# A change to a kernel

A Trainium2 kernel in raw Bass. Each change is traced through the code before it is run; then its result is given, and at the end why.

## The inputs

The reference program's inputs, by name, type and shape:

~~~text
x: float32 [1250, 512]
src: int32 [40000]
dst: int32 [40000]
edge_weight1: float32 [40000, 1]
L0_gnn_eps: float32 [4]
L0_gnn_We: float32 [4, 1, 512]
L0_gnn_be: float32 [4, 512]
L0_gnn_W1: float32 [4, 512, 512]
L0_gnn_b1: float32 [4, 512]
L0_gnn_gamma: float32 [4, 512]
L0_gnn_beta: float32 [4, 512]
L0_gnn_W2: float32 [4, 512, 512]
L0_gnn_b2: float32 [4, 512]
~~~

## The kernel

This version passes the check below. Parts that the changes do not touch are left out, as marked.

~~~python
import numpy as np
import concourse.bass as bass
from concourse import mybir
from contextlib import ExitStack
def gnn_layers(nc, x_pad, src_t, dst_t, w_t, We, be, W1, W2, b2, vectors, eps, out):
    fp32 = mybir.dt.float32
    bf16 = mybir.dt.bfloat16
    i32 = mybir.dt.int32
    ALU = mybir.AluOpType
    ACT = mybir.ActivationFunctionType
    P = 128
    L, D, _ = W1.shape
    C = D // P
    N = out.shape[0]
    BLOCKS = x_pad.shape[0] // P
    T_PAD = src_t.shape[1]
    EDGES = 32 * N
    WIN, RUN, MARGIN = 64, 8, 16
    PAIR = 2 * RUN
    STEP = 2 * PAIR
    T = -(-EDGES // P)
    LAST = T - (BLOCKS - 1) * STEP
    assert T_PAD == BLOCKS * STEP and STEP * P == P * EDGES // N
    QUADS = STEP // 4
    EPS = 1e-05
    TAIL = N - (BLOCKS - 1) * P + MARGIN
    WARM = 4
    GAP = 4
    GUARD = 2 * P
    PLACED = WIN + 2 * MARGIN
    table = nc.dram_tensor("node_table", (N, D), fp32, kind="Internal").ap()
    def quads_of(tiles, pair, sizes, split=RUN):
        ends = np.cumsum(sizes)
        return [[(pair * PAIR + 4 * q + k, pair * PAIR + j, int(j >= split))
                 for k, j in enumerate(tiles[end - size:end])]
                for q, (size, end) in enumerate(zip(sizes, ends))]
    alternating = [k // 2 + RUN * (k % 2) for k in range(PAIR)]
    FULL = quads_of(alternating, 0, [4] * 4) + quads_of(alternating, 1, [4] * 4)
    SHORT = LAST - PAIR
    SPLIT = (SHORT + 1) // 2
    short = [k // 2 + SPLIT * (k % 2) for k in range(SHORT)]
    FINAL = quads_of(alternating, 0, [4] * 4) + quads_of(short, 1, [SHORT - 6, 2, 2, 2], SPLIT)
    def tiles_of(quads, h):
        tiles = [t for q in quads[4 * h:4 * h + 4] for t in q]
        windows = [[t for t in tiles if t[2] == win] for win in (0, 1)]
        return tiles, [w[0] for w in windows], [w[-1] for w in windows]
    ctx = ExitStack()
    with ctx:
        def sb(name, shape, dt=fp32):
            return ctx.enter_context(nc.sbuf_tensor(name, shape, dt))
        def sem(name):
            return ctx.enter_context(nc.semaphore(name))
        rows = sb("rows", [P, STEP, D])
        onehot = sb("onehot", [P, 2, PAIR, WIN])
        x_now = sb("x_now", [P, BLOCKS, D])
        x_in = sb("x_in", [P, BLOCKS, D])
        hT = sb("hT", [P, C, GUARD - MARGIN + BLOCKS * P])
        W1_sb = sb("W1_sb", [P, C, D])
        W2_sb = sb("W2_sb", [P, C, D])
        b2_bc = sb("b2_bc", [P, D])
        be_bc = sb("be_bc", [P, D])
        We_bc = sb("We_bc", [P, D])
# ... lines 63 to 69 left out
        rest = sb("rest", [P, T_PAD])
        w_parts = sb("w_parts", [P, T_PAD + STEP, 3], bf16)
        w_parts_cur = sb("w_parts_cur", [P, STEP, 3], bf16)
        onehot_bf = sb("onehot_bf", [P, 2, PAIR, WIN], bf16)
        negw_all = sb("negw_all", [P, T_PAD])
        row_all = sb("row_all", [P, T_PAD])
        local_all = sb("local_all", [P, T_PAD])
        starts = sb("starts", [P, T_PAD])
        outside = sb("outside", [P, T_PAD])
        src_cur = sb("src_cur", [P, STEP], i32)
        negw_cur = sb("negw_cur", [P, STEP])
        cols = sb("cols", [P, 2 * P])
        part = sb("part", [P, 1])
        upper = sb("upper", [P, 1])
        target = sb("target", [P, 1])
# ... lines 85 to 87 left out
        node = sb("node", [P, BLOCKS])
# ... lines 89 to 116 left out
        def pb(name, shape):
            return ctx.enter_context(nc.psum_tensor(name, shape, fp32))
# ... lines 119 to 122 left out
        y_ps = [pb(f"y_ps{b}", [P, D]) for b in range(3)]
        x_loaded = [sem(f"x_loaded{k}") for k in range(BLOCKS // 2)]
# ... lines 125 to 135 left out
        w_summed = [sem(f"w_summed{h}") for h in range(2)]
        w_cleared = sem("w_cleared")
        negw_ready = sem("negw_ready")
        w_parts_ready = sem("w_parts_ready")
        w_copied = sem("w_copied")
        bad_counted = sem("bad_counted")
        bad_summed = sem("bad_summed")
        w_placed = sem("w_placed")
        w_sum_ready = sem("w_sum_ready")
        x_copied = sem("x_copied")
        flag_ready = sem("flag_ready")
        We_ready = sem("We_ready")
        staged = sem("staged")
        table_written = sem("table_written")
        params_free = sem("params_free")
        params_loaded = sem("params_loaded")
        cols_ready = sem("cols_ready")
        landed = [sem(f"landed{q}") for q in range(QUADS)]
        v_ready = [sem(f"v_ready{q}") for q in range(QUADS)]
        quad_summed = [sem(f"quad_summed{q}") for q in range(QUADS)]
        onehot_ready = sem("onehot_ready")
        pair_copied = [sem(f"pair_copied{h}") for h in range(2)]
        carry_cleared = sem("carry_cleared")
        carry_copied = sem("carry_copied")
# ... lines 160 to 162 left out
        block_summed = sem("block_summed")
        uT_copied = sem("uT_copied")
        h_summed = sem("h_summed")
# ... lines 166 to 174 left out
        bn_ready = sem("bn_ready")
# ... lines 176 to 190 left out
        slow_u = sem("slow_u")
        waited = sem("waited")
        def y_stage(b):
            return rows[:, b, :]
        def table_stage(b):
            return rows[:, STEP // 2 + b, :]
        def last_h(c):
            return h_ps[:, 0, :] if c == 0 else y_ps[c - 1][:, 0:P]
        SLOW_SUMS = 8
        def real_rows(b):
            lo = MARGIN if b == 0 else 0
            hi = TAIL if b == BLOCKS - 1 else P
            cuts = [lo, hi] if hi % 16 == 0 else [lo, hi - hi % 16, hi]
            return [(a, z, b * P - MARGIN + a) for a, z in zip(cuts, cuts[1:])]
        WRITES = 16 * sum(len(real_rows(b)) for b in range(BLOCKS))
        PARAMS = 16 * 7
        def landed_count(q, l, i):
            return 16 * (4 * (BLOCKS - 1) + len(FINAL[q])) * l + 64 * i
        ORDER = [BLOCKS - 1] + list(range(BLOCKS - 1))
        FEW = 2
        GROUPS = [slice(0, FEW), slice(FEW, C)]
        AHEAD = 3
        HR_ORDER = [(m, c) for g in GROUPS for m in range(AHEAD) for c in range(C)[g]]
        HR_ORDER += [(m, c) for m in range(AHEAD, BLOCKS) for c in range(C)]
        def wait_alone(engine, semaphore, value):
            engine.wait_ge(semaphore, value)
            engine.sem_inc(waited, 1)
        x_order = [BLOCKS // 2 - 1] + list(range(BLOCKS // 2 - 1))
        block = ctx.enter_context(nc.Block())
        @block.sync
        def _(sp):
            sp.dma_start(dst_all[:, :], dst_t).then_inc(dst_loaded, 16)
            sp.dma_start(be_bc[:, :], be[0:1, :].to_broadcast([P, D])).then_inc(be_loaded, 16)
            x_blocks = x_pad.rearrange("(b p) d -> p b d", p=P)
            for k in x_order:
                sp.dma_start(x_in[:, 2 * k:2 * k + 2, :], x_blocks[:, 2 * k:2 * k + 2, :]).then_inc(x_loaded[k], 16)
            def write_table(l):
                for k, b in enumerate(ORDER):
                    sp.wait_ge(staged, BLOCKS * l + k + 1)
                    for a, z, n in real_rows(b):
                        sp.dma_start(table[n:n + z - a, :], rows[a:z, STEP // 2 + b, :]).then_inc(table_written, 16)
            write_table(0)
            with sp.Fori(0, L) as l:
                wait_alone(sp, params_free, 3 * l + 3)
                sp.dma_start(eps_cur[:, :], eps[bass.ds(l, 1), :].to_broadcast([P, 1])).then_inc(params_loaded, 16)
                sp.dma_start(vec[:, :, :], vectors[bass.ds(l, 1), :, :, :].rearrange("o p v c -> p (o v) c")).then_inc(params_loaded, 16)
                sp.dma_start(W1_sb[:, :, :], W1[bass.ds(l, 1), :, :].rearrange("o (c p) d -> p (o c) d", p=P)).then_inc(params_loaded, 16)
                sp.dma_start(W2_sb[:, :, :], W2[bass.ds(l, 1), :, :].rearrange("o (c p) d -> p (o c) d", p=P)).then_inc(params_loaded, 16)
                sp.dma_start(b2_bc[:, :], b2[bass.ds(l, 1), :].to_broadcast([P, D])).then_inc(params_loaded, 16)
                sp.dma_start(be_bc[:, :], be[bass.ds(l + 1, 1), :].to_broadcast([P, D])).then_inc(params_loaded, 16)
                sp.dma_start(We_bc[:, :], We[bass.ds(l + 1, 1), :].to_broadcast([P, D])).then_inc(params_loaded, 16)
                with sp.If(l == L - 1):
                    for k, b in enumerate(ORDER):
                        sp.wait_ge(ln_ready, k + 1)
                        for a, z, n in real_rows(b):
                            sp.dma_start(out[n:n + z - a, :], rows[a:z, b, :]).then_inc(out_written, 16)
                with sp.Else():
                    write_table(l + 1)
                sp.nop()
            sp.wait_ge(table_written, L * WRITES)
            sp.wait_ge(out_written, WRITES)
        @block.gpsimd
        def _(pool):
# ... lines 254 to 259 left out
            nc.gpsimd.iota(starts[:, :], [[WIN // 2, T_PAD // RUN], [0, RUN]], base=0, channel_multiplier=0,
                           allow_small_or_imprecise_dtypes=True).then_inc(iotas, 1)
            pool.wait_ge(iotas, 1)
            first = T - SHORT + SPLIT
            nc.gpsimd.iota(starts[:, first:T], [[0, T - first]], base=(T - SHORT) // RUN * (WIN // 2) + WIN // 2,
                           channel_multiplier=0, allow_small_or_imprecise_dtypes=True).then_inc(iotas, 1)
            nc.gpsimd.memset(hT[:, :, 0:GUARD], 0.0)
            nc.gpsimd.memset(carry[:, :], 0.0).then_inc(cleared, 1)
            def gather(quads, l, i):
                for q, quad in enumerate(quads):
                    if q % 4 == 0:
                        pool.wait_ge(cols_ready, 2 * BLOCKS * l + 2 * i + q // 4 + 1)
                    wait_alone(pool, quad_summed[q], BLOCKS * l + i + 1)
                    for slot, tile, _ in quad:
                        nc.gpsimd.indirect_dma_start(
                            rows[:, slot, :], None, table[:, :],
                            bass.IndirectOffsetOnAxis(src_cur[:, tile:tile + 1], 0)).then_inc(landed[q], 16)
            pool.wait_ge(flag_ready, 1)
            slow = pool.value_load(flag[0:1, 0:1], min_val=0, max_val=1)
            with pool.Fori(0, L) as l:
                pool.wait_ge(table_written, WRITES * (l + 1))
                wait_alone(pool, x_updated, BLOCKS * l + 1)
                with pool.If(slow == 0):
                    with pool.Fori(0, BLOCKS - 1) as i:
                        gather(FULL, l, i)
                    gather(FINAL, l, BLOCKS - 1)
                with pool.Else():
                    with pool.Fori(0, T) as t:
                        wait_alone(pool, slow_cols, T * l + t + 1)
                        nc.gpsimd.indirect_dma_start(
                            rows[:, 0, :], None, table[:, :],
                            bass.IndirectOffsetOnAxis(src_one[:, 0:1], 0)).then_inc(slow_landed, 16)
                pool.nop()
        @block.scalar
        def _(act):
            act.dma_start(w_all[:, :], w_t).then_inc(w_loaded, 16)
            act.dma_start(src_all[:, :], src_t).then_inc(src_loaded, 16)
            act.dma_start(We_bc[:, :], We[0:1, :].to_broadcast([P, D])).then_inc(We_loaded, 16)
            def move_parts(step, h):
                nc.scalar.copy(w_parts_cur[:, h * PAIR:(h + 1) * PAIR, :],
                               w_parts[:, bass.ds(STEP * step + h * PAIR, PAIR), :]).then_inc(w_cols_ready[h], 1)
            act.wait_ge(We_loaded, 16)
            nc.scalar.copy(We_ps[:, :], We_bc[:, :]).then_inc(We_ready, 1)
            def move_cols(step, h):
                nc.scalar.copy(src_cur[:, h * PAIR:(h + 1) * PAIR], src_all[:, bass.ds(STEP * step + h * PAIR, PAIR)])
                nc.scalar.copy(negw_cur[:, h * PAIR:(h + 1) * PAIR],
                               negw_all[:, bass.ds(STEP * step + h * PAIR, PAIR)]).then_inc(cols_ready, 1)
            act.wait_ge(src_loaded, 16)
            act.wait_ge(negw_ready, 1)
# ... lines 309 to 313 left out
            with act.Fori(0, BLOCKS) as i:
                for h in range(2):
                    act.wait_ge(w_summed[h], i + 2)
                    nc.scalar.mul(pair_w[:, h, bass.ds(i + 1, 1), :].rearrange("p o k -> p (o k)"),
                                  y_ps[h][:, 0:3], -1.0).then_inc(w_copied, 1)
                    move_parts(i + 1, h)
            for k, loaded in enumerate(x_loaded):
                act.wait_ge(loaded, 16)
                nc.scalar.copy(x_now[:, 2 * k:2 * k + 2, :], x_in[:, 2 * k:2 * k + 2, :]).then_inc(x_copied, 1)
            act.wait_ge(x_copied, len(x_loaded))
            act.wait_ge(w_placed, 1)
            nc.scalar.activation(w_sum[:, :], y_ps[2][:, 0:BLOCKS], ACT.Copy, scale=ok[:, 0:1]).then_inc(w_sum_ready, 1)
            act.wait_ge(w_sum_ready, 1)
            def scale_u(n, i):
                act.wait_ge(block_summed, n + 1)
                nc.scalar.copy(w_sum_cur[:, :], w_sum[:, bass.ds(i, 1)])
                nc.scalar.activation(u[:, :], x_now[:, bass.ds(i, 1), :].rearrange("p o d -> p (o d)"),
                                     ACT.Identity, scale=eps1[:, 0:1]).then_inc(u_scaled, 1)
            def copy_pair(h, n, summed, value):
                act.wait_ge(block_summed, n + 1)
                act.wait_ge(summed, value)
                nc.scalar.copy(pair_sb[:, h, :], pair_ps[h][:, :]).then_inc(pair_copied[h], 1)
            def finish_block(n, i):
                act.wait_ge(block_summed, n + 2)
                act.wait_ge(h_summed, n + 1)
                nc.scalar.copy(uT[:, :, :], uT_ps[:, :, :]).then_inc(uT_copied, 1)
            def finish_h(n, i):
                act.wait_ge(h_summed, n + 2)
                for c in range(C):
                    last = nc.scalar.activation(
                        hT[:, c:c + 1, bass.ds(P * i + GUARD - MARGIN, P)].rearrange("p o n -> p (o n)"),
                        h_ps[:, c, :], ACT.Identity, bias=vec[:, 0, c:c + 1])
                last.then_inc(h_copied, 1)
            act.wait_ge(flag_ready, 1)
            slow = act.value_load(flag[0:1, 0:1], min_val=0, max_val=1)
            with act.Fori(0, L) as l:
# ... lines 350 to 352 left out
                with act.If(slow == 0):
                    with act.Fori(0, BLOCKS - 1) as i:
                        n = BLOCKS * l + i
                        scale_u(n, i)
                        act.wait_ge(v_ready[3], BLOCKS * l + i + 1)
                        move_cols(i + 1, 0)
                        copy_pair(0, n, quad_summed[3], BLOCKS * l + i + 2)
                        act.wait_ge(v_ready[7], BLOCKS * l + i + 1)
                        move_cols(i + 1, 1)
                        copy_pair(1, n, quad_summed[7], BLOCKS * l + i + 2)
                        finish_block(n, i)
                        nc.scalar.copy(carry[3 * P // 4:P, :], pair_sb[3 * P // 4:P, 1, :]).then_inc(carry_copied, 1)
                        finish_h(n, i)
                    i = BLOCKS - 1
# ... lines 367 to 384 left out
                def std_of(g):
                    f = GROUPS[g]
                    act.wait_ge(var_ready, C * l + f.stop)
                    nc.scalar.activation(std[:, f], mv[:, f, 1], ACT.Sqrt, bias=eps_col[:, 0:1]).then_inc(std_ready, 1)
                def bn_relu(b, c):
                    at = GUARD - MARGIN + P * b
                    nc.scalar.activation(hT[:, c, at:at + P], hT[:, c, at:at + P], ACT.Relu,
                                         bias=bn_bias[:, c:c + 1], scale=bn_scale[:, c:c + 1]).then_inc(hr_ready, 1)
                std_of(0)
                act.wait_ge(bn_ready, 2 * l + 1)
                for k, (m, c) in enumerate(HR_ORDER):
# ... lines 396 to 399 left out
                    bn_relu(ORDER[m], c)
                nc.scalar.copy(We_ps[:, :], We_bc[:, :]).then_inc(We_ready, 1)
                move_cols(0, 0)
                move_cols(0, 1)
# ... lines 404 to 407 left out
                                             bias=eps_col[:, 0:1]).then_inc(ln_std_ready, 1)
                with act.Else():
                    for k, b in enumerate(ORDER):
                        act.wait_ge(y_added, BLOCKS * l + k + 1)
                        nc.scalar.activation(x_now[:, b, :], y_stage(b), ACT.Relu,
                                             scale=mask[:, b:b + 1]).then_inc(x_updated, 1)
                    wait_alone(act, x_updated, BLOCKS * (l + 1) + 1)
                act.sem_inc(params_free, 1)
        @block.vector
        def _(dve):
            done = [0]
            def then_wait(ins):
                done[0] += 1
                ins.then_inc(prep, 1)
                dve.wait_ge(prep, done[0])
            nc.vector.memset(ones[:, :], 1.0)
            nc.vector.memset(eps_col[:, :], EPS)
            nc.vector.memset(pair_w[:, :, 0:1, :], 0.0)
            nc.vector.memset(w_parts[:, T_PAD:, :], 0.0)
            for s in w_summed + quad_summed + pair_copied + [carry_copied, block_summed, uT_copied, h_summed,
                                                             h_copied, slow_done, x_updated]:
                dve.sem_inc(s, 1)
            dve.wait_ge(dst_loaded, 16)
            then_wait(nc.vector.tensor_scalar(row_all[:, :], dst_all[:, :], float(MARGIN), None, ALU.add))
            dve.wait_ge(iotas, 2)
            then_wait(nc.vector.tensor_tensor(local_all[:, :], row_all[:, :], starts[:, :], ALU.subtract))
            then_wait(nc.vector.tensor_scalar(outside[:, :], local_all[:, :], 0.0, None, ALU.is_lt))
            nc.vector.scalar_tensor_tensor(outside[:, :], local_all[:, :], float(WIN - 1), outside[:, :],
                                           ALU.is_gt, ALU.add, accum_out=bad[:, :]).then_inc(bad_counted, 1)
            dve.wait_ge(bad_summed, 1)
            then_wait(nc.vector.tensor_scalar(ok[:, :], y_ps[2][:, BLOCKS:BLOCKS + 1], 0.0, None, ALU.is_equal))
            nc.vector.tensor_scalar(flag[:, :], ok[0:1, 0:1], 0.0, None, ALU.is_equal).then_inc(flag_ready, 1)
            def make_onehot(i, h, to, ready, tiles=PAIR):
                nc.vector.tensor_tensor(
                    to[:, h, 0:tiles, :], cols[:, 0:WIN].unsqueeze(1).to_broadcast([P, tiles, WIN]),
                    local_all[:, bass.ds(STEP * i + h * PAIR, tiles)].unsqueeze(2).to_broadcast([P, tiles, WIN]),
                    ALU.is_equal).then_inc(ready, 1)
            dve.wait_ge(be_loaded, 16)
            for b in ORDER:
                dve.wait_ge(x_loaded[b // 2], 16)
                nc.vector.tensor_tensor(table_stage(b), x_in[:, b, :], be_bc[:, :], ALU.add).then_inc(staged, 1)
            dve.wait_ge(w_loaded, 16)
            then_wait(nc.vector.tensor_scalar(negw_all[:, :], w_all[:, :], -1.0, None, ALU.mult))
            dve.sem_inc(negw_ready, 1)
            left = negw_all
            for k in range(3):
                then_wait(nc.vector.tensor_copy(w_parts[:, 0:T_PAD, k], left[:, :]))
                if k < 2:
                    then_wait(nc.vector.tensor_tensor(rest[:, :], left[:, :], w_parts[:, 0:T_PAD, k], ALU.subtract))
                    left = rest
            dve.sem_inc(w_parts_ready, 1)
            nc.vector.tensor_scalar(ident[:, :], cols[:, 0:P], part[:, 0:1], None, ALU.is_equal)
            nc.vector.tensor_scalar(mask_lo[:, :], node[:, :], 0.0, None, ALU.is_ge)
            then_wait(nc.vector.tensor_scalar(upper[:, :], part[:, :], float(WIN), -float(WIN - 2 * MARGIN),
                                              ALU.is_ge, ALU.mult))
            nc.vector.scalar_tensor_tensor(mask[:, :], node[:, :], float(N), mask_lo[:, :], ALU.is_lt, ALU.mult)
            then_wait(nc.vector.scalar_tensor_tensor(target[:, :], part[:, :], float(WIN), upper[:, :],
                                                     ALU.add, ALU.add))
            nc.vector.tensor_scalar(place[:, :], cols[:, :], target[:, 0:1], None,
                                    ALU.is_equal).then_inc(masks_ready, 1)
            dve.wait_ge(staged, BLOCKS)
            dve.wait_ge(We_ready, 1)
            dve.sem_inc(params_free, 3)
            with dve.Fori(0, BLOCKS) as i:
                for h in range(2):
                    dve.wait_ge(w_summed[h], i + 1)
                    make_onehot(i, h, onehot_bf, w_onehot_ready[h])
            def messages(quads, q, l, i):
                quad = quads[q]
                dve.wait_ge(landed[q], landed_count(q, l, i) + 16 * len(quad))
                for slot, tile, _ in quad:
                    last = nc.vector.scalar_tensor_tensor(rows[:, slot, :], We_ps[:, :], negw_cur[:, tile:tile + 1],
                                                          rows[:, slot, :], ALU.mult, ALU.max)
                last.then_inc(v_ready[q], 1)
            def finish_u(n, ready):
                dve.wait_ge(u_scaled, n + 1)
                return nc.vector.scalar_tensor_tensor(u[:, :], We_ps[:, :], w_sum_cur[:, 0:1], u[:, :],
                                                      ALU.mult, ALU.add).then_inc(ready, 1)
            def block_stats(n, i):
                dve.wait_ge(h_copied, n + 1)
                for c in range(C):
                    last = nc.vector.bn_stats(stats[:, c, bass.ds(i, 1), :].rearrange("p o s -> p (o s)"),
                                              hT[:, c:c + 1, bass.ds(P * i, P)].rearrange("p o n -> p (o n)"))
                return last
            def late_stats(slot, a, z):
                for c in range(C):
                    last = nc.vector.bn_stats(stats[:, c, slot, :], hT[:, c, a:z])
                return last
            def mean_and_variance(l, c):
                wait_alone(dve, stats_done, C * l + c + 1)
                nc.vector.bn_aggr(mv[:, c, :], stats[:, c, 2:BLOCKS + 2, :].rearrange("p s k -> p (s k)"),
                                  ).then_inc(var_ready, 1)
            def bn_scales(l, g):
                f = GROUPS[g]
                dve.wait_ge(std_ready, 2 * l + g + 1)
                nc.vector.reciprocal(rstd[:, f], std[:, f]).then_inc(bn_chain, 1)
                dve.wait_ge(bn_chain, 3 * (2 * l + g) + 1)
                dve.wait_ge(params_loaded, PARAMS * (l + 1))
                nc.vector.tensor_tensor(bn_scale[:, f], rstd[:, f], vec[:, 1, f], ALU.mult).then_inc(bn_chain, 1)
                dve.wait_ge(bn_chain, 3 * (2 * l + g) + 2)
                nc.vector.tensor_tensor(bn_shift[:, f], mv[:, f, 0], bn_scale[:, f], ALU.mult).then_inc(bn_chain, 1)
                dve.wait_ge(bn_chain, 3 * (2 * l + g) + 3)
                nc.vector.tensor_tensor(bn_bias[:, f], vec[:, 2, f], bn_shift[:, f], ALU.subtract).then_inc(bn_ready, 1)
            def edge_step(quads, l, i):
                n = BLOCKS * l + i
                for h in range(2):
                    dve.wait_ge(quad_summed[4 * h + 3], BLOCKS * l + i + 1)
                    make_onehot(i, h, onehot, onehot_ready, SHORT if quads is FINAL and h == 1 else PAIR)
                    dve.wait_ge(cols_ready, 2 * BLOCKS * l + 2 * i + h + 1)
                    for q in range(4 * h, 4 * h + 4):
                        messages(quads, q, l, i)
                        if q == 2:
                            finish_u(n, u_ready)
                        if q == 5 and quads is FULL:
                            block_stats(n, i)
                if quads is FINAL:
                    block_stats(n, i)
                    late_stats(BLOCKS, GUARD + (BLOCKS - 2) * P, GUARD - MARGIN + (BLOCKS - 1) * P)
            dve.wait_ge(flag_ready, 1)
            slow = dve.value_load(flag[0:1, 0:1], min_val=0, max_val=1)
            with dve.Fori(0, L) as l:
                dve.wait_ge(x_updated, BLOCKS * l + 1)
                dve.wait_ge(cleared, 1)
                nc.vector.memset(carry[3 * P // 4:P, :], 0.0).then_inc(carry_cleared, 1)
                wait_alone(dve, We_ready, l + 1)
# ... lines 533 to 593 left out
                def add_b2(k, b):
                    dve.wait_ge(y_summed, BLOCKS * l + k + 1)
                    nc.vector.tensor_tensor(y_stage(b), y_ps[k % 3][:, :], b2_bc[:, :], ALU.add).then_inc(y_added, 1)
                    dve.wait_ge(y_added, BLOCKS * l + k + 1)
                with dve.If(l == L - 1):
                    def ln_second(k, b):
                        dve.wait_ge(ln_std_ready, k + 1)
                        nc.vector.reciprocal(ln_rstd[:, b:b + 1], ln_std[:, b:b + 1]).then_inc(ln_scaled, 1)
                        dve.wait_ge(ln_scaled, k + 1)
                        nc.vector.tensor_scalar(y_stage(b), table_stage(b), ln_mv[:, b, 0:1], ln_rstd[:, b:b + 1],
                                                ALU.subtract, ALU.mult).then_inc(ln_ready, 1)
                    for k, b in enumerate(ORDER):
                        add_b2(k, b)
                        nc.vector.scalar_tensor_tensor(table_stage(b), y_stage(b), 0.0, x_in[:, b, :],
                                                       ALU.max, ALU.add).then_inc(ln_chain, 1)
                        dve.wait_ge(ln_chain, 2 * k + 1)
                        nc.vector.bn_stats(ln_stats[:, b, :], table_stage(b)).then_inc(ln_chain, 1)
                        dve.wait_ge(ln_chain, 2 * k + 2)
                        nc.vector.bn_aggr(ln_mv[:, b, :], ln_stats[:, b, :]).then_inc(ln_var_ready, 1)
                        if k:
                            ln_second(k - 1, ORDER[k - 1])
                    ln_second(BLOCKS - 1, ORDER[-1])
                with dve.Else():
                    for k, b in enumerate(ORDER):
                        add_b2(k, b)
                        nc.vector.scalar_tensor_tensor(table_stage(b), y_stage(b), 0.0, be_bc[:, :],
                                                       ALU.max, ALU.add).then_inc(staged, 1)
                    wait_alone(dve, staged, BLOCKS * (l + 2))
                dve.sem_inc(params_free, 1)
        @block.tensor
        def _(pe):
            pe.wait_ge(bad_counted, 1)
            nc.tensor.matmul(y_ps[2][:, BLOCKS:BLOCKS + 1], ones[:, :], bad[:, :],
                             start=True, stop=True).then_inc(bad_summed, 1)
            def sum_w(quads, h, i):
                pe.wait_ge(w_onehot_ready[h], i + 1)
                pe.wait_ge(w_cols_ready[h], i + 1)
                tiles, firsts, lasts = tiles_of(quads, h)
                for t in tiles:
                    _, tile, win = t
                    last = nc.tensor.matmul(y_ps[h][WIN * win:WIN * (win + 1), 0:3],
                                            onehot_bf[:, h, tile - h * PAIR, :], w_parts_cur[:, tile, :],
                                            start=t in firsts, stop=t in lasts)
                last.then_inc(w_summed[h], 1)
# ... lines 638 to 646 left out
            for k in range(3):
                for m, (at, h, first) in enumerate(sources):
                    last = nc.tensor.matmul(y_ps[2][:, 0:BLOCKS], place[:, at:at + P],
                                            pair_w[:, h, first:first + BLOCKS, k],
                                            start=(k == 0 and m == 0), stop=(k == 2 and m == 2))
            last.then_inc(w_placed, 1)
            def sum_pair(quads, h, l, i):
                pe.wait_ge(pair_copied[h], BLOCKS * l + i + 1)
                pe.wait_ge(onehot_ready, 2 * BLOCKS * l + 2 * i + h + 1)
                _, firsts, lasts = tiles_of(quads, h)
                for q in range(4 * h, 4 * h + 4):
                    pe.wait_ge(v_ready[q], BLOCKS * l + i + 1)
                    for t in quads[q]:
                        slot, tile, win = t
                        last = nc.tensor.matmul(pair_ps[h][WIN * win:WIN * (win + 1), :],
                                                onehot[:, h, tile - h * PAIR, :], rows[:, slot, :],
                                                start=t in firsts, stop=t in lasts)
                    last.then_inc(quad_summed[q], 1)
                    if q == 2:
                        open_block(BLOCKS * l + i, l, i, True)
                    if q == 4:
                        add_first_pair(BLOCKS * l + i)
            def open_block(n, l, i, pairs):
                pe.wait_ge(u_ready, n + 1)
                pe.wait_ge(uT_copied, n + 1)
                chunks = [slice(c * P, (c + 1) * P) for c in range(C)]
                for c, f in enumerate(chunks):
                    last = nc.tensor.matmul(uT_ps[:, c, :], u[:, f], ident[:, :], start=(c == 0),
                                            stop=not pairs, skip_group_check=True)
                if not pairs:
                    last.then_inc(block_summed, 1)
                    return
                pe.wait_ge(carry_cleared, l + 1)
                pe.wait_ge(carry_copied, (BLOCKS - 1) * l + i + 1)
                for c, f in enumerate(chunks):
                    nc.tensor.matmul(uT_ps[:, c, 0:PLACED - WIN], carry[:, f], place[:, P:WIN + PLACED],
                                     start=False, stop=False, skip_group_check=True)
            def add_first_pair(n):
                pe.wait_ge(pair_copied[0], n + 2)
                for c in range(C):
                    f = slice(c * P, (c + 1) * P)
                    nc.tensor.matmul(uT_ps[:, c, 0:PLACED], pair_sb[:, 0, f], place[:, WIN:WIN + PLACED],
                                     start=False, stop=False, skip_group_check=True)
            def close_block(n):
                pe.wait_ge(pair_copied[1], n + 2)
                for c in range(C):
                    last = nc.tensor.matmul(uT_ps[:, c, WIN:P], pair_sb[:, 1, c * P:(c + 1) * P],
                                            place[:, WIN:P], start=False, stop=True, skip_group_check=True)
                last.then_inc(block_summed, 1)
# ... lines 696 to 708 left out
            def idle_products(to, times):
                for _ in range(times):
                    nc.tensor.matmul(to, onehot_bf[:, 0, 0:2, :].rearrange("p t n -> p (t n)"),
                                     onehot_bf[:, 1, 0:8, :].rearrange("p t n -> p (t n)"), start=True, stop=True)
# ... lines 713 to 757 left out
def kernel(**inputs):
    import concourse.bacc as bacc
    from concourse.bass_utils import run_bass_kernel_spmd
    P, STEP, MARGIN = 128, 32, 16
    x = np.asarray(inputs["x"])
    N, D = x.shape
    src, dst, w = (np.asarray(inputs[k]).reshape(-1) for k in ("src", "dst", "edge_weight1"))
    blocks = -(-(N + MARGIN) // P)
    edges = blocks * STEP * P
    def padded(a, size, fill, before=0):
        out = np.full((size,) + a.shape[1:], fill, a.dtype)
        out[before:before + a.shape[0]] = a
        return out
    def by_tile(a, fill):
        return np.ascontiguousarray(padded(a, edges, fill).reshape(-1, P).T)
    We, be, W1, b1, gamma, beta, W2, b2, eps = (
        np.asarray(inputs["L0_gnn_" + k]) for k in ("We", "be", "W1", "b1", "gamma", "beta", "W2", "b2", "eps"))
    L = W1.shape[0]
    vectors = np.stack([v.reshape(L, D // P, P).transpose(0, 2, 1) for v in (b1, gamma, beta)], axis=2)
    arrays = {
        "x_pad": padded(x, blocks * P, 0, before=MARGIN),
        "src_t": by_tile(src, 0),
        "dst_t": by_tile(dst, N),
        "w_t": by_tile(w, 0),
        "We": padded(We.reshape(L, D), L + 1, 0),
        "be": padded(be, L + 1, 0),
        "W1": W1, "W2": W2, "b2": b2,
        "vectors": np.ascontiguousarray(vectors),
        "eps": eps.reshape(L, 1),
    }
    nc = bacc.Bacc("TRN2", target_bir_lowering=False, num_devices=1)
    args = [nc.dram_tensor(name, a.shape, mybir.dt.from_np(a.dtype), kind="ExternalInput").ap()
            for name, a in arrays.items()]
    out = nc.dram_tensor("out", (N, D), mybir.dt.float32, kind="ExternalOutput").ap()
# ... lines 792 to 795 left out
~~~

## The check

Each version is built for the chip and then run in the instruction-level simulator with its race detector on. The run must end, and the outputs must be finite and agree with the reference within bounds. A version can fail by a data race, a semaphore race, a deadlock, NaN or inf, wrong values, a read of memory that it has not written, or a refusal by the build. The simulator fills memory that was never written with NaN and refuses most reads of bytes that still belong to an earlier tile.

## Change 1, to the kernel above

~~~diff
--- before.py
+++ after.py
@@ -2,7 +2,7 @@
 import concourse.bass as bass
 from concourse import mybir
 from contextlib import ExitStack
-def gnn_layers(nc, x_pad, src_t, dst_t, w_t, We, be, W1, W2, b2, vectors, eps, out):
+def gnn_layers(nc, x_pad, src_t, src_late, dst_t, w_t, We, be, W1, W2, b2, vectors, eps, out):
     fp32 = mybir.dt.float32
     bf16 = mybir.dt.bfloat16
     i32 = mybir.dt.int32
@@ -36,6 +36,10 @@
                 for q, (size, end) in enumerate(zip(sizes, ends))]
     alternating = [k // 2 + RUN * (k % 2) for k in range(PAIR)]
     FULL = quads_of(alternating, 0, [4] * 4) + quads_of(alternating, 1, [4] * 4)
+    GATHERED = STEP - 1
+    FULL_GATHERS = [sum(tile != GATHERED for _, tile, _ in quad) for quad in FULL]
+    SHARE = [0, 8, 0, 8, 4, 10, 0, 0]
+    assert sum(SHARE) == 3 * BLOCKS
     SHORT = LAST - PAIR
     SPLIT = (SHORT + 1) // 2
     short = [k // 2 + SPLIT * (k % 2) for k in range(SHORT)]
@@ -53,7 +57,9 @@
         rows = sb("rows", [P, STEP, D])
         onehot = sb("onehot", [P, 2, PAIR, WIN])
         x_now = sb("x_now", [P, BLOCKS, D])
-        x_in = sb("x_in", [P, BLOCKS, D])
+        table_parts = sb("table_parts", [P, 3, BLOCKS, D], bf16)
+        src_bc = sb("src_bc", [P, BLOCKS - 1, P], i32)
+        src_onehot = sb("src_onehot", [P, BLOCKS, P], bf16)
         hT = sb("hT", [P, C, GUARD - MARGIN + BLOCKS * P])
         W1_sb = sb("W1_sb", [P, C, D])
         W2_sb = sb("W2_sb", [P, C, D])
@@ -75,7 +81,6 @@
         row_all = sb("row_all", [P, T_PAD])
         local_all = sb("local_all", [P, T_PAD])
         starts = sb("starts", [P, T_PAD])
-        outside = sb("outside", [P, T_PAD])
         src_cur = sb("src_cur", [P, STEP], i32)
         negw_cur = sb("negw_cur", [P, STEP])
         cols = sb("cols", [P, 2 * P])
@@ -142,7 +147,12 @@
         bad_summed = sem("bad_summed")
         w_placed = sem("w_placed")
         w_sum_ready = sem("w_sum_ready")
-        x_copied = sem("x_copied")
+        src_bc_loaded = sem("src_bc_loaded")
+        x_reloaded = [sem(f"x_reloaded{k}") for k in range(BLOCKS // 2)]
+        src_onehot_ready = sem("src_onehot_ready")
+        tile_gathered = sem("tile_gathered")
+        tile_moved = sem("tile_moved")
+        split = [sem(f"split{k}") for k in range(4)]
         flag_ready = sem("flag_ready")
         We_ready = sem("We_ready")
         staged = sem("staged")
@@ -194,6 +204,10 @@
             return rows[:, b, :]
         def table_stage(b):
             return rows[:, STEP // 2 + b, :]
+        def rest_stage(k):
+            return rows[:, BLOCKS + k % (STEP // 2 - BLOCKS), :]
+        def x_slot(b):
+            return BLOCKS + b if b < STEP // 2 - BLOCKS else STEP // 2 + 4 + b
         def last_h(c):
             return h_ps[:, 0, :] if c == 0 else y_ps[c - 1][:, 0:P]
         SLOW_SUMS = 8
@@ -205,13 +219,33 @@
         WRITES = 16 * sum(len(real_rows(b)) for b in range(BLOCKS))
         PARAMS = 16 * 7
         def landed_count(q, l, i):
-            return 16 * (4 * (BLOCKS - 1) + len(FINAL[q])) * l + 64 * i
+            return 16 * (FULL_GATHERS[q] * (BLOCKS - 1) + len(FINAL[q])) * l + 16 * FULL_GATHERS[q] * i
         ORDER = [BLOCKS - 1] + list(range(BLOCKS - 1))
         FEW = 2
         GROUPS = [slice(0, FEW), slice(FEW, C)]
         AHEAD = 3
         HR_ORDER = [(m, c) for g in GROUPS for m in range(AHEAD) for c in range(C)[g]]
         HR_ORDER += [(m, c) for m in range(AHEAD, BLOCKS) for c in range(C)]
+        def first_part(k, n):
+            nc.scalar.copy(table_parts[:, 0, ORDER[k], :], table_stage(ORDER[k])).then_inc(split[0], 1)
+        def take_rest(engine, ops, k, n):
+            b = ORDER[k]
+            engine.wait_ge(split[0], n + k + 1)
+            ops.tensor_tensor(rest_stage(k), table_stage(b), table_parts[:, 0, b, :], ALU.subtract).then_inc(split[1], 1)
+        def second_part(act, k, n):
+            act.wait_ge(split[1], n + k + 1)
+            nc.scalar.copy(table_parts[:, 1, ORDER[k], :], rest_stage(k)).then_inc(split[2], 1)
+        def third_part(engine, ops, k, n):
+            b = ORDER[k]
+            engine.wait_ge(split[2], n + k + 1)
+            ops.tensor_tensor(table_parts[:, 2, b, :], rest_stage(k), table_parts[:, 1, b, :],
+                              ALU.subtract).then_inc(split[3], 1)
+        def split_table(engine, ops, n):
+            for k in range(BLOCKS):
+                take_rest(engine, ops, k, n)
+                if k:
+                    third_part(engine, ops, k - 1, n)
+            third_part(engine, ops, BLOCKS - 1, n)
         def wait_alone(engine, semaphore, value):
             engine.wait_ge(semaphore, value)
             engine.sem_inc(waited, 1)
@@ -223,13 +257,15 @@
             sp.dma_start(be_bc[:, :], be[0:1, :].to_broadcast([P, D])).then_inc(be_loaded, 16)
             x_blocks = x_pad.rearrange("(b p) d -> p b d", p=P)
             for k in x_order:
-                sp.dma_start(x_in[:, 2 * k:2 * k + 2, :], x_blocks[:, 2 * k:2 * k + 2, :]).then_inc(x_loaded[k], 16)
+                sp.dma_start(x_now[:, 2 * k:2 * k + 2, :], x_blocks[:, 2 * k:2 * k + 2, :]).then_inc(x_loaded[k], 16)
             def write_table(l):
                 for k, b in enumerate(ORDER):
                     sp.wait_ge(staged, BLOCKS * l + k + 1)
                     for a, z, n in real_rows(b):
                         sp.dma_start(table[n:n + z - a, :], rows[a:z, STEP // 2 + b, :]).then_inc(table_written, 16)
             write_table(0)
+            sp.dma_start(src_bc[:, :, :].rearrange("q b p -> q (b p)"),
+                         src_late.to_broadcast([P, (BLOCKS - 1) * P])).then_inc(src_bc_loaded, 16)
             with sp.Fori(0, L) as l:
                 wait_alone(sp, params_free, 3 * l + 3)
                 sp.dma_start(eps_cur[:, :], eps[bass.ds(l, 1), :].to_broadcast([P, 1])).then_inc(params_loaded, 16)
@@ -240,6 +276,10 @@
                 sp.dma_start(be_bc[:, :], be[bass.ds(l + 1, 1), :].to_broadcast([P, D])).then_inc(params_loaded, 16)
                 sp.dma_start(We_bc[:, :], We[bass.ds(l + 1, 1), :].to_broadcast([P, D])).then_inc(params_loaded, 16)
                 with sp.If(l == L - 1):
+                    sp.wait_ge(bn_ready, 2 * L)
+                    for k in x_order:
+                        sp.dma_start(rows[:, x_slot(2 * k):x_slot(2 * k) + 2, :],
+                                     x_blocks[:, 2 * k:2 * k + 2, :]).then_inc(x_reloaded[k], 16)
                     for k, b in enumerate(ORDER):
                         sp.wait_ge(ln_ready, k + 1)
                         for a, z, n in real_rows(b):
@@ -269,11 +309,16 @@
                 for q, quad in enumerate(quads):
                     if q % 4 == 0:
                         pool.wait_ge(cols_ready, 2 * BLOCKS * l + 2 * i + q // 4 + 1)
+                    if q == BLOCKS // 4:
+                        wait_alone(pool, split[3], BLOCKS * (l + 1))
                     wait_alone(pool, quad_summed[q], BLOCKS * l + i + 1)
                     for slot, tile, _ in quad:
+                        if tile == GATHERED:
+                            continue
                         nc.gpsimd.indirect_dma_start(
                             rows[:, slot, :], None, table[:, :],
                             bass.IndirectOffsetOnAxis(src_cur[:, tile:tile + 1], 0)).then_inc(landed[q], 16)
+            split_table(pool, nc.gpsimd, 0)
             pool.wait_ge(flag_ready, 1)
             slow = pool.value_load(flag[0:1, 0:1], min_val=0, max_val=1)
             with pool.Fori(0, L) as l:
@@ -298,6 +343,12 @@
             def move_parts(step, h):
                 nc.scalar.copy(w_parts_cur[:, h * PAIR:(h + 1) * PAIR, :],
                                w_parts[:, bass.ds(STEP * step + h * PAIR, PAIR), :]).then_inc(w_cols_ready[h], 1)
+            for k in range(BLOCKS):
+                act.wait_ge(staged, k + 1)
+                first_part(k, 0)
+                if k:
+                    second_part(act, k - 1, 0)
+            second_part(act, BLOCKS - 1, 0)
             act.wait_ge(We_loaded, 16)
             nc.scalar.copy(We_ps[:, :], We_bc[:, :]).then_inc(We_ready, 1)
             def move_cols(step, h):
@@ -317,10 +368,8 @@
                     nc.scalar.mul(pair_w[:, h, bass.ds(i + 1, 1), :].rearrange("p o k -> p (o k)"),
                                   y_ps[h][:, 0:3], -1.0).then_inc(w_copied, 1)
                     move_parts(i + 1, h)
-            for k, loaded in enumerate(x_loaded):
+            for loaded in x_loaded:
                 act.wait_ge(loaded, 16)
-                nc.scalar.copy(x_now[:, 2 * k:2 * k + 2, :], x_in[:, 2 * k:2 * k + 2, :]).then_inc(x_copied, 1)
-            act.wait_ge(x_copied, len(x_loaded))
             act.wait_ge(w_placed, 1)
             nc.scalar.activation(w_sum[:, :], y_ps[2][:, 0:BLOCKS], ACT.Copy, scale=ok[:, 0:1]).then_inc(w_sum_ready, 1)
             act.wait_ge(w_sum_ready, 1)
@@ -357,6 +406,8 @@
                         act.wait_ge(v_ready[3], BLOCKS * l + i + 1)
                         move_cols(i + 1, 0)
                         copy_pair(0, n, quad_summed[3], BLOCKS * l + i + 2)
+                        act.wait_ge(tile_gathered, (BLOCKS - 1) * l + i + 2)
+                        nc.scalar.copy(rows[:, GATHERED, :], y_ps[0][:, :]).then_inc(tile_moved, 1)
                         act.wait_ge(v_ready[7], BLOCKS * l + i + 1)
                         move_cols(i + 1, 1)
                         copy_pair(1, n, quad_summed[7], BLOCKS * l + i + 2)
@@ -411,6 +462,11 @@
                         act.wait_ge(y_added, BLOCKS * l + k + 1)
                         nc.scalar.activation(x_now[:, b, :], y_stage(b), ACT.Relu,
                                              scale=mask[:, b:b + 1]).then_inc(x_updated, 1)
+                        act.wait_ge(staged, BLOCKS * (l + 1) + k + 1)
+                        first_part(k, BLOCKS * (l + 1))
+                        if k:
+                            second_part(act, k - 1, BLOCKS * (l + 1))
+                    second_part(act, BLOCKS - 1, BLOCKS * (l + 1))
                     wait_alone(act, x_updated, BLOCKS * (l + 1) + 1)
                 act.sem_inc(params_free, 1)
         @block.vector
@@ -424,15 +480,15 @@
             nc.vector.memset(eps_col[:, :], EPS)
             nc.vector.memset(pair_w[:, :, 0:1, :], 0.0)
             nc.vector.memset(w_parts[:, T_PAD:, :], 0.0)
-            for s in w_summed + quad_summed + pair_copied + [carry_copied, block_summed, uT_copied, h_summed,
+            for s in w_summed + quad_summed + pair_copied + [carry_copied, tile_gathered, block_summed, uT_copied, h_summed,
                                                              h_copied, slow_done, x_updated]:
                 dve.sem_inc(s, 1)
             dve.wait_ge(dst_loaded, 16)
             then_wait(nc.vector.tensor_scalar(row_all[:, :], dst_all[:, :], float(MARGIN), None, ALU.add))
             dve.wait_ge(iotas, 2)
             then_wait(nc.vector.tensor_tensor(local_all[:, :], row_all[:, :], starts[:, :], ALU.subtract))
-            then_wait(nc.vector.tensor_scalar(outside[:, :], local_all[:, :], 0.0, None, ALU.is_lt))
-            nc.vector.scalar_tensor_tensor(outside[:, :], local_all[:, :], float(WIN - 1), outside[:, :],
+            then_wait(nc.vector.tensor_scalar(rest[:, :], local_all[:, :], 0.0, None, ALU.is_lt))
+            nc.vector.scalar_tensor_tensor(rest[:, :], local_all[:, :], float(WIN - 1), rest[:, :],
                                            ALU.is_gt, ALU.add, accum_out=bad[:, :]).then_inc(bad_counted, 1)
             dve.wait_ge(bad_summed, 1)
             then_wait(nc.vector.tensor_scalar(ok[:, :], y_ps[2][:, BLOCKS:BLOCKS + 1], 0.0, None, ALU.is_equal))
@@ -445,7 +501,7 @@
             dve.wait_ge(be_loaded, 16)
             for b in ORDER:
                 dve.wait_ge(x_loaded[b // 2], 16)
-                nc.vector.tensor_tensor(table_stage(b), x_in[:, b, :], be_bc[:, :], ALU.add).then_inc(staged, 1)
+                nc.vector.tensor_tensor(table_stage(b), x_now[:, b, :], be_bc[:, :], ALU.add).then_inc(staged, 1)
             dve.wait_ge(w_loaded, 16)
             then_wait(nc.vector.tensor_scalar(negw_all[:, :], w_all[:, :], -1.0, None, ALU.mult))
             dve.sem_inc(negw_ready, 1)
@@ -474,8 +530,10 @@
                     make_onehot(i, h, onehot_bf, w_onehot_ready[h])
             def messages(quads, q, l, i):
                 quad = quads[q]
-                dve.wait_ge(landed[q], landed_count(q, l, i) + 16 * len(quad))
+                dve.wait_ge(landed[q], landed_count(q, l, i) + 16 * sum(tile != GATHERED for _, tile, _ in quad))
                 for slot, tile, _ in quad:
+                    if tile == GATHERED:
+                        dve.wait_ge(tile_moved, (BLOCKS - 1) * l + i + 1)
                     last = nc.vector.scalar_tensor_tensor(rows[:, slot, :], We_ps[:, :], negw_cur[:, tile:tile + 1],
                                                           rows[:, slot, :], ALU.mult, ALU.max)
                 last.then_inc(v_ready[q], 1)
@@ -510,6 +568,12 @@
                 nc.vector.tensor_tensor(bn_bias[:, f], vec[:, 2, f], bn_shift[:, f], ALU.subtract).then_inc(bn_ready, 1)
             def edge_step(quads, l, i):
                 n = BLOCKS * l + i
+                if quads is FULL:
+                    dve.wait_ge(tile_gathered, (BLOCKS - 1) * l + i + 1)
+                    nc.vector.tensor_tensor(
+                        src_onehot[:, :, :], node[:, :].unsqueeze(2).to_broadcast([P, BLOCKS, P]),
+                        src_bc[:, bass.ds(i, 1), :].to_broadcast([P, BLOCKS, P]),
+                        ALU.is_equal).then_inc(src_onehot_ready, 1)
                 for h in range(2):
                     dve.wait_ge(quad_summed[4 * h + 3], BLOCKS * l + i + 1)
                     make_onehot(i, h, onehot, onehot_ready, SHORT if quads is FINAL and h == 1 else PAIR)
@@ -523,6 +587,7 @@
                 if quads is FINAL:
                     block_stats(n, i)
                     late_stats(BLOCKS, GUARD + (BLOCKS - 2) * P, GUARD - MARGIN + (BLOCKS - 1) * P)
+            dve.wait_ge(src_bc_loaded, 16)
             dve.wait_ge(flag_ready, 1)
             slow = dve.value_load(flag[0:1, 0:1], min_val=0, max_val=1)
             with dve.Fori(0, L) as l:
@@ -604,7 +669,8 @@
                                                 ALU.subtract, ALU.mult).then_inc(ln_ready, 1)
                     for k, b in enumerate(ORDER):
                         add_b2(k, b)
-                        nc.vector.scalar_tensor_tensor(table_stage(b), y_stage(b), 0.0, x_in[:, b, :],
+                        dve.wait_ge(x_reloaded[b // 2], 16)
+                        nc.vector.scalar_tensor_tensor(table_stage(b), y_stage(b), 0.0, rows[:, x_slot(b), :],
                                                        ALU.max, ALU.add).then_inc(ln_chain, 1)
                         dve.wait_ge(ln_chain, 2 * k + 1)
                         nc.vector.bn_stats(ln_stats[:, b, :], table_stage(b)).then_inc(ln_chain, 1)
@@ -618,6 +684,13 @@
                         add_b2(k, b)
                         nc.vector.scalar_tensor_tensor(table_stage(b), y_stage(b), 0.0, be_bc[:, :],
                                                        ALU.max, ALU.add).then_inc(staged, 1)
+                        if k:
+                            take_rest(dve, nc.vector, k - 1, BLOCKS * (l + 1))
+                        if k > 1:
+                            third_part(dve, nc.vector, k - 2, BLOCKS * (l + 1))
+                    take_rest(dve, nc.vector, BLOCKS - 1, BLOCKS * (l + 1))
+                    for k in (BLOCKS - 2, BLOCKS - 1):
+                        third_part(dve, nc.vector, k, BLOCKS * (l + 1))
                     wait_alone(dve, staged, BLOCKS * (l + 2))
                 dve.sem_inc(params_free, 1)
         @block.tensor
@@ -662,10 +735,24 @@
                                                 onehot[:, h, tile - h * PAIR, :], rows[:, slot, :],
                                                 start=t in firsts, stop=t in lasts)
                     last.then_inc(quad_summed[q], 1)
+                    if quads is FULL and SHARE[q]:
+                        gather_share(q, l, i)
                     if q == 2:
                         open_block(BLOCKS * l + i, l, i, True)
                     if q == 4:
                         add_first_pair(BLOCKS * l + i)
+            def gather_share(q, l, i):
+                products = [(part, b) for part in range(3) for b in range(BLOCKS)]
+                start = sum(SHARE[:q])
+                if start == 0:
+                    pe.wait_ge(src_onehot_ready, (BLOCKS - 1) * l + i + 1)
+                    pe.wait_ge(split[3], BLOCKS * (l + 1))
+                for m in range(start, start + SHARE[q]):
+                    part, b = products[m]
+                    last = nc.tensor.matmul(y_ps[0][:, :], src_onehot[:, b, :], table_parts[:, part, b, :],
+                                            start=(m == 0), stop=(m == len(products) - 1))
+                if start + SHARE[q] == len(products):
+                    last.then_inc(tile_gathered, 1)
             def open_block(n, l, i, pairs):
                 pe.wait_ge(u_ready, n + 1)
                 pe.wait_ge(uT_copied, n + 1)
@@ -777,6 +864,8 @@
     arrays = {
         "x_pad": padded(x, blocks * P, 0, before=MARGIN),
         "src_t": by_tile(src, 0),
+        "src_late": np.ascontiguousarray(
+            padded(src, edges, 0).reshape(blocks, STEP, P)[:-1, -1].reshape(1, -1)),
         "dst_t": by_tile(dst, N),
         "w_t": by_tile(w, 0),
         "We": padded(We.reshape(L, D), L + 1, 0),
~~~

### Trace

1. Hunks, in order.
   - The signature gains `src_late`.
   - Constants `GATHERED` = 31, `FULL_GATHERS` and `SHARE` are added.
   - `x_in` leaves; `table_parts`, `src_bc` and `src_onehot` arrive; `outside` becomes `rest`.
   - Semaphore `x_copied` leaves; `src_bc_loaded`, `x_reloaded`, `src_onehot_ready`, `tile_gathered`, `tile_moved` and `split` arrive.
   - Helpers map `rows` slots (`rest_stage`, `x_slot`) and split the table into three bf16 parts.
   - SP loads `x_now` directly, loads `src_bc`, and reloads x in the last layer.
   - Pool splits the first table, skips tile 31 and waits on `split[3]`.
   - ACT copies parts, and copies `y_ps[0]` to `rows[:, 31]`.
   - DVE builds `src_onehot`, waits on `tile_moved` and splits later tables.
   - PE adds `gather_share` into `y_ps[0]`.
   - The host builds `src_late`.

2. Sizes. `sum(SHARE)` = 30, so the assert needs BLOCKS = 10. `rest_stage` gives slots 10..15, `table_stage` 16..25 and `y_stage` 0..9. `x_slot` gives 10..15 for b = 0..5 and 26..29 for b = 6..9. Pairs starting at 0, 2, 4, 6 and 8 stay contiguous, and the staging regions are disjoint except that `rest_stage` and `x_slot` share 10..15, used in different layers' ends.

3. Does slot 31 hold tile 31? In `alternating`, k = 15 gives j = 7 + 8 = 15, so quad 7's last entry is slot 16+12+3 = 31, tile 31. `FULL_GATHERS` is [4]*7 + [3]. FINAL's short half must have a tile 31 only if SHORT = 16; its sizes `[SHORT - 6, 2, 2, 2]` put at most 4 in a four-slot quad, so SHORT is at most 10 and tile 31 is absent. For q = 7, i = 0 the wait is 48 and for i = 8 it is 432, above the per-layer base `16*(3*9+2)*l`. Pool's increments match.

4. Host order. `by_tile` puts edge t*128+p at column t, partition p. `reshape(blocks, STEP, P)[:-1, -1]` takes tile 32i+31 for i = 0..8. The dict order matches the signature, and `src_bc` is [128, 9*128]. The mask tests `node` against 0 and N, which agrees with node = b*128 + p - 16, the row that `table_stage(b)` holds at partition p. The product therefore selects table[src]. Three bf16 parts carry 24 bits. Padding rows multiply 0: setup gives 0 + be, and later layers give relu(y) + be, already consumed through `mask` in x_now's update, so finite values are expected there.

5. First split. ACT waits `staged` k+1, copies part 0 and raises `split[0]`. Pool take_rest(0) waits 1, take_rest(1) waits 2, and third_part(0) waits `split[2]` >= 1. ACT's second_part(0) waits `split[1]` >= 1, after first_part(1). No circle forms. At k = 6 Pool rewrites slot 10; third_part(4) has already waited `split[2]` >= 5, so ACT's read of it is over. The last trip, third_part(9), waits 10. Pool operands are all SBUF, as the Trainium skill's page on GPSIMD requires. Each Pool read of a Pool result also passes through ACT's semaphore.

6. Can gathers overwrite staging? Slots 0..7 (quads 0, 1) are outside the table and remainder regions. At `q == BLOCKS // 4`, q = 2, Pool waits `split[3]` >= 10(l+1), before slots 8..11. That count covers ACT's part reads and both subtractions. `table_written` covers the stores' reads. This closes.

7. Later splits. DVE iteration k stages k, then take_rest(k-1) waits `split[0]` >= n+k, given by ACT's iteration k-1. third_part(k-2) waits `split[2]` >= n+k-1, given by second_part(k-2) in that same ACT iteration. ACT's second_part(k-2) there needs take_rest(k-2), from DVE iteration k-1. Trips 1, 5 and 9 all run back to earlier work. After the loop, take_rest(9), third_part(8) and third_part(9) match ACT's trailing second_part(9). take_rest(6) comes after third_part(4), so slot 10 is free.

8. Do Pool and DVE increments of `split[1]` or `split[3]` meet one wait ambiguously? DVE's first needs `split[0]` >= 11. ACT waited `split[1]` >= 10 during setup, and PE waited `split[3]` >= 10 before the gather on which DVE's quad 7 depends. They are ordered.

9. PE per step. q = 1 issues products 0..7, q = 3 8..15, q = 4 16..19 and q = 5 20..29 with the increment. `start` appears only on m = 0, and matmuls between, in `pair_ps` and `uT_ps`, lie in other tensors. D must reach 512 for `last_h` to use all `y_ps`, so each fills a bank; the PSUM page's zero region is bank-local. The operands are bf16 SBUF, K = M = 128 and at most 512 columns.

10. `tile_gathered` starts at 1. DVE's overwrite of `src_onehot` waits 9l+i+1: 1 at the first step, 10 at l = 1, i = 0, which is all nine earlier gathers. ACT waits 9l+i+2, this step's. `tile_moved` reaches 9l+i+1, which DVE awaits before slot 31.

11. Can PE restart `y_ps[0]` while ACT still reads it? The next start waits `src_onehot_ready`; DVE issues that after quad 7, which waited `tile_moved`. In FINAL, `last_h(1)` follows the same path through `v_ready[7]`. DVE's `y_ps[0]` reads at layer end precede the next layer's onehot, since `y_added` is awaited. Idle products' targets are left out (lines 713 to 757), so they cannot be checked.

12. Can ACT overwrite slot 31 while PE reads it? In step i-1, `copy_pair(1, ...)` waited `quad_summed[7]` for that step. At a new layer the last user was step 8, also awaited; FINAL does not use slot 31.

13. Is there a circle within a step? ACT waits for PE's q = 5, which needs `v_ready[5]` and `pair_copied[0]`. The pair copy is issued earlier on ACT. DVE's q = 5 needs columns moved in the previous step, and `block_stats` comes after q = 5 and needs h from the previous step. None waits on ACT's new copy.

14. Final x reload. SP waits `bn_ready` >= 2L, two per layer. The statistics require the last block's sums, so message slots 10..15 and 26..29 are finished with. DVE waits `x_reloaded[b // 2]` before reading. Parameter loads were issued earlier on SP, so `bn_scales` is not blocked. The table staging writes touch 16..25 only.

15. Removed `x_in` copy. DVE waits each `x_loaded` before reading `x_now`; ACT still waits all five before `scale_u`. `rest` replaces `outside` with the same shape, and its later use is on DVE after `bad_summed`.

16. Space. Added: 30720 + 4608 + 2560 = 37888 bytes; removed: 20480 + 1280 = 21760; growth is 16128 bytes. The visible large tensors are heavy (rows alone 65536), but several allocations are left out, so the total cannot be formed. This is the principal open risk. `src_onehot` compares fp32 with int32; the vector page says integers are converted, exact below 2^24.

17. Weighing. No ordering, count or value fault follows from the printed lines. The riskiest new access is PE's rewrite of `y_ps[0]` against ACT's copy, closed by `dve.wait_ge(tile_moved, ...)` ahead of the next `src_onehot`. Remaining doubts are SBUF space and idle-product targets. The forecast is a pass.

Verdict before the run: it passes the check (chance of passing: 80 in 100).

### Result

The version passed the check.

## Why change 1 passed

A near version failed with a data race:

~~~text
RaceCondition: Single-core race (core 0)
WRITE(rows) without proper synchronization with prior op READ(rows) which is Pool instruction #31, but this WRITE is only synchronized with Pool instructions through #30. The current op is SDMA packets on SWDGE queue 0 (qPoolDynamic) engines 0,1,2,3,4,5,6,7,8,9,10,11,12,13,14,15 (#12 on engine 0).
Prior Instruction I-245 :  PL TensorTensor wait:S[split2]>=9 out=[dt.bfloat16@table_parts_set+13824:[[15360, 128], [1, 512]]] in=[dt.float32@rows_set+6144:[[16384, 128], [1, 512]], dt.bfloat16@table_parts_set+8704:[[15360, 128], [1, 512]]] op=AluOpType.subtract  update:S[split3]++1
[cut]
~~~

From that version to this one:

~~~diff
--- before.py
+++ after.py
@@ -310,4 +310,6 @@
                     if q % 4 == 0:
                         pool.wait_ge(cols_ready, 2 * BLOCKS * l + 2 * i + q // 4 + 1)
+                    if q == BLOCKS // 4:
+                        wait_alone(pool, split[3], BLOCKS * (l + 1))
                     wait_alone(pool, quad_summed[q], BLOCKS * l + i + 1)
                     for slot, tile, _ in quad:
~~~

The easiest place to break is Pool's own hand-over. `split_table(pool, nc.gpsimd, 0)` reads `rows` slots 10..15, and the same queue then issues gathers into them. Issue order gives no completion: the Trainium skill's GPSIMD page says completion gates what waits on the instruction's semaphore and does not hold back the next Pool instruction.

The near version lacks `wait_alone(pool, split[3], BLOCKS * (l + 1))`. In its message, `table_parts_set+13824` is part 2, block 7 (10240 + 7*512), and `wait:S[split2]>=9` gives k = 8. So the read is `third_part` of k = 8, and `rows_set+6144` is slot 12, which is `rest_stage(8)`. The racing write is likely quad 3's first gather, into slot 12.

Pool is ordered only through #30, likely the last `take_rest`, because the chain through ACT proves that one. The last two `third_part` reads (slots 12 and 13) have only `split[3]` to prove them. Slot 13 would likely race too; not run.

In this version Pool waits at q = 2, before slots 8..15, for all ten increments. That covers both reads, and the reads of slots 16..25 before quad 4. In later layers DVE does the split, and the target 10(l+1) covers it as well.

On a chip. No chip run of this version is shown, and a pass in the simulator leaves that open.

The trace in hindsight. The forecast was right. Step 6 decided it: quads 0 and 1 use slots 0..7, and the wait for 10(l+1) comes before slots 8..11 and covers "ACT's part reads and both subtractions". That is the hand-over the near version lost, though step 17 ranked the `y_ps[0]` rewrite as riskiest. Step 4's `node` layout, step 11's `last_h` path and idle products, and step 16's space total rested on left-out lines. The result settles that the build found room, took the operands, and met no conflict there in the simulator. Growth recounts as 37888 - 21760 = 16128 bytes.

To carry over. When Pool compute reads a buffer that later gathers on the Pool queue overwrite, look for a wait on the semaphore of the last such reads before the first overlapping gather. Check which reads an indirect chain through another engine leaves unproved.
